# A change to a kernel

A Trainium2 kernel in raw Bass. Each change is traced through the code before it is run; then its result is given, and at the end why.

## The inputs

From the reference program:

~~~python
kernel_name = 'mk_conv_seq_d4_conv_nchw192_r2_d48526'
~~~

The reference program's inputs, by name, type and shape:

~~~text
x: float32 [4, 96, 64, 64]
L0_conv_norm_w: float32 [96]
L0_conv_norm_b: float32 [96]
L0_conv_w_in: float32 [192, 96]
L0_conv_ssm_in_w: float32 [192, 96]
L0_conv_x_proj_w: float32 [4, 24, 96]
L0_conv_dt_w: float32 [4, 96, 8]
L0_conv_dt_b: float32 [4, 96]
L0_conv_A_logs: float32 [384, 8]
L0_conv_Ds: float32 [384]
L0_conv_out_norm_w: float32 [96]
L0_conv_out_norm_b: float32 [96]
L0_conv_ssm_out_w: float32 [96, 96]
L0_conv_w_out: float32 [96, 96]
L1_conv_norm1_g: float32 [96]
L1_conv_norm1_b: float32 [96]
L1_conv_w_sed: float32 [16, 96, 96]
L1_conv_proj_w: float32 [96, 96]
L1_conv_proj_b: float32 [96]
L1_conv_norm2_g: float32 [96]
L1_conv_norm2_b: float32 [96]
L1_conv_fc1_w: float32 [96, 384]
L1_conv_fc1_b: float32 [384]
L1_conv_fc2_w: float32 [384, 96]
L1_conv_fc2_b: float32 [96]
L2_conv_bn_gamma: float32 [96]
L2_conv_bn_beta: float32 [96]
L2_conv_qkv_w: float32 [288, 96]
L2_conv_qkv_b: float32 [288]
L2_conv_dm_w: float32 [49, 32, 7, 7]
L2_conv_dm_b: float32 [49]
L2_conv_rel_bias: float32 [49, 6]
L2_conv_proj_w: float32 [96, 96]
L2_conv_proj_b: float32 [96]
L2_conv_c1_w: float32 [384, 96]
L2_conv_c1_b: float32 [384]
L2_conv_c2_w: float32 [96, 384]
L2_conv_c2_b: float32 [96]
L3_conv_x_proj_weight: float32 [4, 38, 96]
L3_conv_dt_projs_weight: float32 [4, 96, 6]
L3_conv_dt_projs_bias: float32 [4, 96]
L3_conv_A_logs: float32 [384, 16]
L3_conv_Ds: float32 [384]
L3_conv_ln_g: float32 [1, 96, 1, 1]
L3_conv_ln_b: float32 [1, 96, 1, 1]
~~~

## The kernel

This version passes the check below. Parts that the changes do not touch are left out, as marked.

~~~python
from contextlib import ExitStack
import numpy as np
import concourse.bass as bass
from concourse import mybir
ALU = mybir.AluOpType
ACT = mybir.ActivationFunctionType
AX_X = mybir.AxisListType.X
F32 = mybir.dt.float32
F32R = mybir.dt.float32r
HL = ("high", "low")
LN_EXP = "natural_log_exp_and_others"
B, C, H, W = 4, 96, 64, 64
HW = H * W
T = B * HW
N = 512
TILES = T // N
EPS = 1e-5
VAR_SCALE = 2.0 ** -12
# ... lines 19 to 25 stand in the diff
        sem = lambda name: ctx.enter_context(nc.semaphore(name))
        center = sb("l0_center", [C, C])
        mean_w = sb("l0_mean_w", [C, C])
        w_in1 = sb("l0_w_in1", [C, C])
        ssm_in = sb("l0_ssm_in", [C, 2 * C])
# ... lines 31 to 68 stand in the diff
            "centered", "squared", "var", "lnvar", "rstd", "normed", "xn"))
# ... lines 70 to 93 stand in the diff
                sp_.dma_start(dst, src).then_inc(s_w, 16)
            for b in range(B):
                sp_.dma_start(X[:, b * HW:(b + 1) * HW], x[b]).then_inc(s_x[b], 16)
        @block.tensor
        def _(pe):
            pe.wait_ge(s_w, 16 * len(weights))
            pe.matmul(banks[0:C, 0, 0:2 * C], w_in1[:], ssm_in[:], start=True, stop=True).then_inc(s_setup, 1)
# ... lines 101 to 107 stand in the diff
                    pe.wait_ge(s_y, n - SLOTS + 1)
                    mm = pe.matmul(p_c[:, 0, :], center[:], a[:, n % SLOTS, :], start=True, stop=True)
                if n < TILES:
                    pe.wait_ge(s_x[n // (TILES // B)], 16)
# ... lines 112 to 144 stand in the diff
                pe.wait_ge(s_silu, m + 1)
                if m:
                    pe.wait_ge(s_lo, m)
                    pe.wait_ge(s_bcp, m)
                pe.matmul(p_bcd, w_bcd[:], a[:, m % SLOTS, :], start=True, stop=True).then_inc(s_bcd, 1)
# ... lines 150 to 187 stand in the diff
            all_steps(step, project)
        @block.scalar
        def _(act):
# ... lines 191 to 205 stand in the diff
                for j in range(GROUP):
                    m = GROUP * g + j
                    p_z, p_g, p_u = p_in[j % 2]
                    act.wait_ge(s_in, 3 * m + 1)
                    if m >= SLOTS:
# ... lines 211 to 263 stand in the diff
            dve.memset(bc_split[:].bitcast(F32), 0.0)
            dve.memset(eps[:, 1:2], 0.5 * float(np.log(VAR_SCALE)))
            dve.memset(eps[:, 0:1], EPS * VAR_SCALE).then_inc(s_const, 1)
            dve.wait_ge(s_setup, 1)
            dve.tensor_copy(w_u[:], banks[0:C, 0, 0:2 * C]).then_inc(s_setup_cp, 1)
# ... lines 269 to 275 stand in the diff
            def normalise(n):
                part = parts_of(n)
                dve.wait_ge(s_rstd, n + 1)
                if n:
                    dve.wait_ge(s_xn, min(n, TILES))
# ... lines 281 to 295 stand in the diff
            def rank_low(m):
                dve.wait_ge(s_hi, m + 1)
                dve.tensor_tensor(split[2 * KR:3 * KR, m % 2, :], p_bcd[0:KR], split[0:KR, m % 2, :],
                                  ALU.subtract).then_inc(s_lo, 1)
            def bc_product(m):
                dve.wait_ge(s_bs, m + 1)
                if m:
                    dve.wait_ge(s_blo, m)
                dve.tensor_tensor(bcp[:], p_bcd[96:128], bs[96:128], ALU.mult).then_inc(s_bcp, 1)
# ... lines 305 to 401 stand in the diff
    xp = w["L0_conv_x_proj_w"]
    per_direction = lambda a: np.reshape(a, (K, C)).T
    rank = xp[:, :R].reshape(K * R, C).T
    b_rows, c_rows = (xp[:, R + j * S:R + (j + 1) * S].reshape(K * S, C).T for j in range(2))
    dt_rank = np.zeros((K, R, K, C), np.float32)
    pick = np.zeros((3, K, S, K, C), np.float32)
    for k in range(K):
        dt_rank[k, :, k] = w["L0_conv_dt_w"][k].T
        pick[0:2, k, :, k] = 1
    return {
        "center": np.eye(C, dtype=np.float32) - np.float32(1 / C),
        "mean_w": np.full((C, C), 1 / C, np.float32),
        "w_in1": w["L0_conv_w_in"][:C],
# ... lines 415 to 427 stand in the diff
        if len(a) == 1:
            return a
        h = len(a) // 2
        return np.concatenate([conj(a[:h]), -a[h:]])
    def mult(a, b):
        if len(a) == 1:
            return a * b
        h = len(a) // 2
        a1, a2, b1, b2 = a[:h], a[h:], b[:h], b[h:]
        return np.concatenate([mult(a1, b1) - mult(conj(b2), a2), mult(b2, a1) + mult(a2, conj(b1))])
    eye = np.eye(16, dtype=np.float32)
    return [[int(mult(eye[i], eye[i ^ k])[k]) for k in range(16)] for i in range(16)]
def sedenion_block(nc, w, X):
    P = 16
    HALVES = T // P // N
    HT = TILES // HALVES
# ... lines 444 to 447 left out
    with ExitStack() as ctx:
        sb = lambda name, shape, dt=F32: ctx.enter_context(nc.sbuf_tensor(name, shape, dt))
        sem = lambda name: ctx.enter_context(nc.semaphore(name))
# ... lines 451 to 458 left out
        cols = sb("l1_cols", [C, 6])
        fc1_b = sb("l1_fc1_b", [128, FB])
        eps = sb("l1_eps", [C, 2])
        s_w, s_const = sem("l1_weights"), sem("l1_constants")
        a_sems = [sem("l1a_" + n) for n in ("xc", "xsq", "var", "lnvar", "rstd", "xhat", "normed", "xn_high", "xn_low",
                                            "weights_high")]
        b_sems = [sem("l1b_" + n) for n in ("y", "gelu_y", "projected", "x1_written", "xc", "xsq", "var", "lnvar",
                                            "rstd", "xhat", "h_in", "fc1", "gelu_h", "fc2", "x_written",
                                            "h_in_high", "h_in_low", "h_high", "h_low")]
        for half in range(HALVES):
            with ExitStack() as part:
                sb = lambda name, shape, dt=F32: part.enter_context(nc.sbuf_tensor(name, shape, dt))
                ps = lambda name, shape: part.enter_context(nc.psum_tensor(name, shape, F32))
                if half == 0:
# ... lines 473 to 475 left out
                    weights = [(center[:], w["center"]), (mean_w[:], w["mean_w"]), (cols[:], w["cols"]),
# ... lines 477 to 508 left out
                    def step(t, q, ahead):
                        if ahead >= 3:
                            center_tile(t + 3, (q + 3) % DEPTH)
                        if ahead >= 1:
                            var_tile(t + 1, (q + 1) % DEPTH)
# ... lines 514 to 520 left out
                def _(act):
# ... lines 522 to 524 left out
                    def step(t, q, ahead):
                        if ahead >= 2:
                            square_tile(t + 2, (q + 2) % DEPTH)
                        act.wait_ge(s_var, t + 1)
                        act.activation(rstd[:, q, :], p_var[q][:], ACT.Ln, bias=eps[:, 0:1], scale=VAR_SCALE).then_inc(s_lnv, 1)
                        act.wait_ge(s_lnv, t + 1)
                        act.activation(rstd[:, q, :], rstd[:, q, :], ACT.Exp, bias=eps[:, 1:2], scale=-0.5).then_inc(s_rstd, 1)
                    act.preload_act_table_set(LN_EXP)
                    act.wait_ge(s_const, 1)
# ... lines 534 to 542 left out
                def _(dve):
                    def step(t, q, ahead):
                        dve.wait_ge(s_rstd, t + 1)
                        dve.tensor_tensor(xhat[:, q % 2, :], p_xc[q][:], rstd[:, q, :], ALU.mult).then_inc(s_xhat, 1)
                        dve.wait_ge(s_xhat, t + 1 + XHAT0)
                        dve.wait_ge(s_lo, rows * (t - 1) + LO0)
                        dve.tensor_scalar(normed[:, q % 2, :], xhat[:, q % 2, :], cols[:, 0:1], cols[:, 1:2],
                                          ALU.mult, ALU.add).then_inc(s_normed, 1)
                        dve.wait_ge(s_normed, t + 1)
                        for v in range(rows):
                            dve.tensor_copy(by_place(xn[0], rows * (t - half * HT) + v), tokens(q, v)).then_inc(s_hi, 1)
                    if half == 0:
                        dve.sem_inc(s_xhat, XHAT0)
                        dve.memset(eps[:, 1:2], 0.5 * float(np.log(VAR_SCALE)))
                        dve.memset(eps[:, 0:1], EPS * VAR_SCALE).then_inc(s_const, 1)
# ... lines 558 to 561 left out
                        dve.tensor_scalar(w_neg[0][:], w_pos[0][:], -1.0, None, ALU.mult).then_inc(s_const, 1)
                    all_tiles(dve, step)
                @block.gpsimd
                def _(pool):
                    def step(t, q, ahead):
                        for v in range(rows):
                            pool.wait_ge(s_hi, rows * t + v + 1)
                            pool.nop(nofuse=True)
                            pool.tensor_tensor(by_place(xn[1], rows * (t - half * HT) + v), tokens(q, v),
                                               by_place(xn[0], rows * (t - half * HT) + v), ALU.subtract).then_inc(s_lo, 1)
                    if half == 0:
# ... lines 573 to 575 left out
                        for low, full, high in ((w_pos[1], w_sed, w_pos[0]), (w_neg[1], w_pos[0], w_sed),
                                                (w_fc1[1], fc1, w_fc1[0]), (w_fc2[1], fc2, w_fc2[0])):
                            pool.tensor_tensor(low[:], full[:], high[:], ALU.subtract)
                    all_tiles(pool, step)
            with ExitStack() as part:
                sb = lambda name, shape, dt=F32: part.enter_context(nc.sbuf_tensor(name, shape, dt))
                ps = lambda name, shape: part.enter_context(nc.psum_tensor(name, shape, F32))
# ... lines 583 to 595 left out
                (s_y, s_gy, s_pr, s_x1, s_xc, s_xsq, s_var, s_lnv, s_rstd, s_xhat, s_hin, s_fc1, s_h, s_fc2, s_out,
# ... lines 597 to 599 left out
                def _(pe):
# ... lines 601 to 604 left out
                    def product(k, i):
                        weight = w_pos if SIGNS[i][k] > 0 else w_neg
                        mm = three_passes(p_y[k % 2][:], [part[:, i ^ k, :] for part in weight],
                                          [part[:, i, :] for part in xn], i == 0, i == P - 1)
                        if i == P - 1:
                            mm.then_inc(s_y, 1)
                    def project(tile):
                        pe.wait_ge(s_gy, tile + 1)
                        pe.wait_ge(s_out, tile - 1 + OUT0)
                        pe.matmul(p_x1[:], w_proj[:], act_y[:], start=True, stop=True).then_inc(s_pr, 1)
                    def centered(tile, par):
                        pe.wait_ge(s_x1, tile + 1)
                        pe.matmul(p_xc[:], center[:], x1[:, par, :], start=True, stop=True).then_inc(s_xc, 1)
                    def variance(tile):
                        pe.wait_ge(s_xsq, tile + 1)
                        pe.matmul(p_var[:], mean_w[:], xsq[:], start=True, stop=True).then_inc(s_var, 1)
# ... lines 621 to 625 left out
                    def mlp_out(tile):
                        for f in range(FB):
                            pe.wait_ge(s_h_lo, FB * tile + f + 1)
                            mm = three_passes(p_out[:], [part[:, f, :] for part in w_fc2],
                                              [part[:, f, :] for part in h_hl], f == 0, f == FB - 1)
                        mm.then_inc(s_fc2, 1)
                    for k in range(P + 2):
                        before, before2 = half * P + k - 1, half * P + k - 2
                        for i in range(P):
                            if k < P:
                                product(k, i)
                            if 0 < k <= P:
                                if i == 1:
                                    project(before)
                                if i == 6:
                                    centered(before, (k - 1) % 2)
# ... lines 642 to 668 left out
                def _(dve):
# ... lines 670 to 681 left out
                    def normalise(tile):
                        dve.wait_ge(s_rstd, tile + 1)
                        dve.tensor_tensor(h_in[:], p_xc[:], rstd[:], ALU.mult).then_inc(s_xhat, 1)
                        dve.wait_ge(s_xhat, tile + 1)
                        dve.tensor_scalar(h_in[:], h_in[:], cols[:, 3:4], cols[:, 4:5],
                                          ALU.mult, ALU.add).then_inc(s_hin, 1)
                        dve.wait_ge(s_hin, tile + 1)
                        dve.tensor_copy(h_in_hl[0][:], h_in[:]).then_inc(s_in_hi, 1)
                    def write_x(k, tile):
                        dve.wait_ge(s_fc2, tile + 1)
                        dve.scalar_tensor_tensor(x_place(k), as_x(p_out[:]), cols[:, 5:6], as_x(x1[:, k % 2, :]),
                                                 ALU.add, ALU.add).then_inc(s_out, 1)
# ... lines 694 to 727 left out
HEADS, HD, WIN = 6, 16, 7
# ... lines 729 to 737 left out
def attention_qkv(nc, w, X, qkv_d, v_d, x_d):
    QK = 2
    with ExitStack() as ctx:
        sb = lambda name, shape, dt=F32: ctx.enter_context(nc.sbuf_tensor(name, shape, dt))
        ps = lambda name, shape: ctx.enter_context(nc.psum_tensor(name, shape, F32))
        sem = lambda name: ctx.enter_context(nc.semaphore(name))
        w_qkv = sb("l2a_w_qkv", [C, 3, C])
        cols = sb("l2a_cols", [C, 8])
        stats = sb("l2a_stats", [C, TILES, 6])
        moments = sb("l2a_moments", [C, 2])
        bias = sb("l2a_bias", [C, 3])
# ... lines 749 to 758 left out
        s_xn, s_mm, s_qk, s_hi, s_lo, s_v = (sem("l2a_" + n) for n in (
# ... lines 760 to 797 left out
        def _(pe):
            def qkv(t, par, first=False):
# ... lines 800 to 803 left out
                for g in range(3):
                    mm = pe.matmul(p_qkv[par][g][:], w_qkv[:, g, :], xn[:, par, :], start=True, stop=True)
# ... lines 806 to 891 left out
def attention_heads(nc, w, qkv_d, v_d, o_d):
    SHIFTS, GROUPS = 4, 2
    CH = 2 * HD
    CP = 8
    HALVES = 2
    HP_PAIRS = PAIRS // HALVES
    CHUNKS = HP_PAIRS // CP
# ... lines 899 to 919 left out
    with ExitStack() as ctx:
        sb = lambda name, shape, dt=F32: ctx.enter_context(nc.sbuf_tensor(name, shape, dt))
        ps = lambda name, shape: ctx.enter_context(nc.psum_tensor(name, shape, F32))
        sem = lambda name: ctx.enter_context(nc.semaphore(name))
# ... lines 924 to 941 left out
        s_w, s_o = sem("l2b_weights"), sem("l2b_o_stored")
        s_img = [sem(f"l2b_img{i}_loaded") for i in range(2)]
        s_v = [sem(f"l2b_v{i}_loaded") for i in range(2)]
        s_bias, s_this, s_conv, s_log, s_turn, s_peak, s_sub, s_exp = (sem("l2b_" + n) for n in (
            "bias", "this_bias", "conv", "logits", "turned", "peak", "shifted", "exp"))
        s_tot, s_rcp, s_vcp, s_pp, s_pv, s_sum, s_osum = (sem("l2b_" + n) for n in (
# ... lines 948 to 1027 left out
        def _(pe):
            def conv(j, n, first=False):
# ... lines 1030 to 1036 left out
                for at, (w_part, x_part, g, dx) in enumerate(passes):
                    row = 2 * CP * ch + SHIFTS * g
                    mm = pe.matmul(p_conv[n % 2][:], w_conv[w_part][:, g, dx, :],
# ... lines 1040 to 1042 left out
            def turn(j, half, g, first=False):
                if not first:
                    pe.wait_ge(s_sub, j * TURNS + max(g - 2, 0))
                for x in range(XT):
                    mm = pe.transpose(p_turn[g % 3][:, x].rearrange("q r t -> q (r t)"),
# ... lines 1048 to 1060 left out
        def _(act):
            def bias(j, head):
# ... lines 1063 to 1172 left out
        def _(pool):
            def scale(j, half):
# ... lines 1175 to 1198 left out
def attention_out(nc, w, X, o_d, x_d):
# ... lines 1200 to 1203 left out
    with ExitStack() as ctx:
        sb = lambda name, shape, dt=F32: ctx.enter_context(nc.sbuf_tensor(name, shape, dt))
        ps = lambda name, shape: ctx.enter_context(nc.psum_tensor(name, shape, F32))
        sem = lambda name: ctx.enter_context(nc.semaphore(name))
# ... lines 1208 to 1213 left out
        cols = sb("l2c_cols", [C, 2])
# ... lines 1215 to 1223 left out
        s_pr, s_x1, s_x1_hi, s_x1_lo, s_c1, s_h, s_h_hi, s_h_lo, s_c2, s_out = (sem("l2c_" + n) for n in (
# ... lines 1225 to 1246 left out
        def _(pe):
# ... lines 1248 to 1251 left out
            def step(t, q, project, mlp_in, mlp_out, load, image):
# ... lines 1253 to 1269 left out
                if mlp_out:
                    pe.wait_ge(s_out, t - 1 + OUT0)
                    for f in range(FB):
                        pe.wait_ge(s_h_lo, FB * t + f + 1 + HLO0)
                        mm = three_passes(p_out[par][:], [part[:, f, :] for part in w_c2],
# ... lines 1275 to 1283 left out
            def step(t, q, project, mlp_in, mlp_out, load, image):
                if mlp_in:
                    for f in range(FB):
                        act.wait_ge(s_c1, FB * (t + 1) + f + 1 + C10)
                        act.wait_ge(s_h_lo, FB * (t - 1) + f + 1 + HLO0)
                        act.activation(h[:, 1 - q % 2, f, :], p_h[f][:], ACT.Gelu, bias=c1_b[:, f:f + 1]).then_inc(s_h, 1)
# ... lines 1290 to 1329 left out
            def step(t, q, project, mlp_in, mlp_out, load, image):
                par = q % 2
                if project:
                    pool.wait_ge(s_x1_hi, t + 3)
                    pool.tensor_tensor(x1_hl[1][:, par, :], x1[:, (q + 2) % KEEP, :], x1_hl[0][:, par, :], ALU.subtract).then_inc(s_x1_lo, 1)
                if mlp_in:
                    for f in range(FB):
                        pool.wait_ge(s_h_hi, FB * (t + 1) + f + 1)
                        pool.tensor_tensor(h_hl[1][:, 1 - par, f, :], h[:, 1 - par, f, :], h_hl[0][:, 1 - par, f, :],
                                           ALU.subtract).then_inc(s_h_lo, 1)
            pool.sem_inc(s_h_lo, HLO0)
            all_tiles(pool, step)
def local_attention_layout(w):
# ... lines 1343 to 1346 left out
    scale = np.where(is_q, np.float32(HD ** -0.5), np.float32(1)).astype(np.float32)
# ... lines 1348 to 1354 left out
    return {
# ... lines 1356 to 1359 left out
        "dm_b": np.tile(g["dm_b"], 2)[:, None],
        "rel_b": np.tile(g["rel_bias"], (2, 1)),
# ... lines 1362 to 1367 left out
def selective_scan(nc, w, X, du_d):
    K, S, R, DL = 4, 16, 6, 8
    G = C // DL
    Q = 48
    PARTS = C // Q
    CHUNKS = HW // N
# ... lines 1374 to 1379 left out
    BUS = 3
    RING = 8
    ON_POOL = (5, 11)
# ... lines 1383 to 1385 left out
    GRP = [(i % YT) * YJ + i // YT for i in range(G)]
    with ExitStack() as ctx:
        sb = lambda name, shape, dt=F32: ctx.enter_context(nc.sbuf_tensor(name, shape, dt))
        ps = lambda name, shape: ctx.enter_context(nc.psum_tensor(name, shape, F32))
        sem = lambda name: ctx.enter_context(nc.semaphore(name))
        xp_dt = sb("l3_xp_dt", [R, K, C])
        dt_w = sb("l3_dt_w", [R, K, C])
        w_dt = sb("l3_w_dt", [C, K, C])
        w_rep = sb("l3_w_rep", [C, K, 2, 128])
        pick = sb("l3_pick", [C, Q // DL, 128], F32R)
# ... lines 1396 to 1401 left out
        cols = sb("l3_cols", [C, 2 * K])
        d_sum = sb("l3_d_sum", [C, 1])
# ... lines 1404 to 1425 left out
        p_bc = ps("l3_p_bc", [128, N])
        s_w, s_setup, s_setup_cp, s_a, s_xt = (sem("l3_" + n) for n in (
            "weights", "setup_mm", "setup_copied", "a", "xt_written"))
        s_dt, s_abs, s_relu, s_exp, s_onee, s_kept, s_log = (sem("l3_" + n) for n in (
            "dt_mm", "dt_abs", "dt_relu", "dt_exp", "one_plus_e", "e_kept", "log_of_one_plus_e"))
# ... lines 1431 to 1437 left out
        s_rep, s_da, s_bu, s_h, s_hc, s_ymm, s_ysum, s_y = (sem("l3_" + n) for n in (
            "delta_replicated", "da", "bu", "h", "hc", "y_triple", "y_whole", "y_taken"))
# ... lines 1440 to 1517 left out
            def step(n, par, more):
                for i in range(RING, G):
                    replicate_du(n, par, i)
                if more:
                    sp_.wait_ge(s_rep, G * n)
                    sp_.nop(nofuse=True)
                    restack(n + 1, 1 - par)
                    store_du(n + 1, 1 - par)
                    for i in range(RING):
                        replicate_du(n + 1, 1 - par, i)
# ... lines 1528 to 1544 left out
            def dt_mm(m, b, k, c, copied):
                pe.wait_ge(s_lo, m + LO0)
                pe.nop(nofuse=True)
                pe.wait_ge(s_ccp, copied + CCP0)
                pe.nop(nofuse=True)
                pe.matmul(p_bc[0:C, :], w_dt[:, k, :], u_of(b, k, c), start=True, stop=True).then_inc(s_dt, 1)
# ... lines 1551 to 1696 left out
            def b_copy(m, par):
                act.wait_ge(s_b, m + 1)
                act.nop(nofuse=True)
                act.wait_ge(s_pbu, len(ON_POOL) * m + PBU0)
                act.nop(nofuse=True)
                act.activation(b_sb[:], p_b[par][:], ACT.Copy).then_inc(s_bcp, 1)
# ... lines 1703 to 1797 left out
            def step(b, n, k, c, par, n1, n2, before):
                if k == 0 and isinstance(c, int) and c == CHUNKS - 1:
                    pool.wait_ge(s_xt, CHUNKS * b + CHUNKS)
                    pool.nop(nofuse=True)
                for i in range(G):
                    if i + BU_AHEAD in ON_POOL:
                        times_b(n, i + BU_AHEAD, par)
                    if n1 and i == 2:
                        delta_u(n + 1, *n1)
                    times_c(n, i, par)
# ... lines 1808 to 1846 left out
            def step(b, n, k, c, par, n1, n2, before):
                for i in range(G):
                    if i < G - 1 and i + 1 not in ON_POOL:
                        times_b(n, i + 1, par)
                    if i == G - 1 and n1:
                        times_b(n + 1, 0, 1 - par)
                    scan(n, k, c, i, par)
# ... lines 1854 to 1856 left out
def channel_norm_out(nc, w, X, out):
    DEPTH = 4
    ST = 2 * N
    with ExitStack() as ctx:
        sb = lambda name, shape, dt=F32: ctx.enter_context(nc.sbuf_tensor(name, shape, dt))
        ps = lambda name, shape: ctx.enter_context(nc.psum_tensor(name, shape, F32))
        sem = lambda name: ctx.enter_context(nc.semaphore(name))
        center = sb("l3n_center", [C, C])
        mean_w = sb("l3n_mean_w", [C, C])
        cols = sb("l3n_cols", [C, 2])
# ... lines 1867 to 1873 left out
        s_w, s_const, s_xc, s_xsq, s_var, s_lnv, s_rstd, s_xhat, s_res = (sem("l3n_" + n) for n in (
            "weights", "constants", "xc", "xsq", "var", "lnvar", "rstd", "xhat", "result"))
# ... lines 1876 to 1906 left out
            def step(t, q, ahead):
                if ahead >= 3:
                    center_tile(t + 3, (q + 3) % DEPTH)
                if ahead >= 1:
                    var_tile(t + 1, (q + 1) % DEPTH)
# ... lines 1912 to 1921 left out
            def step(t, q, ahead):
                if ahead >= 2:
                    square_tile(t + 2, (q + 2) % DEPTH)
                act.wait_ge(s_var, t + 1)
                act.activation(rstd[:, q, :], p_var[q][:], ACT.Ln, bias=eps[:, 0:1], scale=WIDE_VAR_SCALE).then_inc(s_lnv, 1)
                act.wait_ge(s_lnv, t + 1)
                act.activation(rstd[:, q, :], rstd[:, q, :], ACT.Exp, bias=eps[:, 1:2], scale=-0.5).then_inc(s_rstd, 1)
# ... lines 1929 to 1935 left out
            def step(t, q, ahead):
                dve.wait_ge(s_rstd, t + 1)
                dve.tensor_tensor(xhat[:, q % 2, :], p_xc[q][:], rstd[:, q, :], ALU.mult).then_inc(s_xhat, 1)
                dve.wait_ge(s_xhat, t + 1 + XHAT0)
                if q % 2 == 0:
                    dve.wait_ge(s_store[q // 2], 4 * (t - q) + STORE0)
                dve.tensor_scalar(result[:, q // 2, q % 2 * N:(q % 2 + 1) * N], xhat[:, q % 2, :],
                                  cols[:, 0:1], cols[:, 1:2], ALU.mult, ALU.add).then_inc(s_res, 1)
# ... lines 1944 to 1950 left out
def selective_scan_layout(w):
    g = {n[len("L3_conv_"):]: a for n, a in w.items() if n.startswith("L3_conv_")}
    K, S, R, DL, Q = 4, 16, 6, 8, 48
    G = C // DL
    xp = g["x_proj_weight"]
    bc = xp[:, R:].reshape(K, 2, S, 1, C)
    pick = np.zeros((C // Q, Q, Q // DL, S, DL), np.float32)
# ... lines 1958 to 1989 left out
def build(nc, x, w, out):
# ... lines 1991 to 1995 left out
    with ExitStack() as ctx:
        X = ctx.enter_context(nc.sbuf_tensor("x_front", [C, T], F32))
# ... lines 1998 to 2015 left out
        return nc.dram_tensor(name, a.shape, mybir.dt.from_np(a.dtype), kind="ExternalInput").ap()
# ... lines 2017 to 2023 left out
~~~

## The check

Each version is built for the chip and then run in the instruction-level simulator with its race detector on. The run must end, and the outputs must be finite and agree with the reference within bounds. A version can fail by a data race, a semaphore race, a deadlock, NaN or inf, wrong values, a read of memory that it has not written, or a refusal by the build. The simulator fills memory that was never written with NaN and refuses most reads of bytes that still belong to an earlier tile.

## Change 1, to the kernel above

~~~diff
--- before.py
+++ after.py
@@ -19,7 +19,8 @@
 WIDE_VAR_SCALE = 2.0 ** -46
 def gated_ssm_block(nc, x, w, X):
     K, S, R = 4, 8, 8
-    GROUP, SLOTS = 4, 8
+    CHUNKS = K * C // 128
+    GROUP, SLOTS, GATE_SLOTS = 4, 8, 10
     KR, KS = K * R, K * S
     with ExitStack() as ctx:
         sb = lambda name, shape, dt=F32: ctx.enter_context(nc.sbuf_tensor(name, shape, dt))
@@ -31,38 +32,38 @@
         w_u = sb("l0_w_u", [C, 2 * C])
         w_g = sb("l0_w_g", [C, C])
         w_bcd = sb("l0_w_bcd", [C, 128])
-        w_dt = sb("l0_w_dt", [3 * KR, K, C], F32R)
-        pick = sb("l0_pick", [3 * KS, K, C], F32R)
+        w_dt = sb("l0_w_dt", [3 * KR, CHUNKS, 128], F32R)
+        pick = sb("l0_pick", [3 * KS, CHUNKS, 128], F32R)
+        fold = sb("l0_fold", [128, CHUNKS, C])
         w_so = sb("l0_w_so", [C, C])
         w_o = sb("l0_w_o", [C, C])
-        cols = sb("l0_cols", [C, 12])
+        cols = sb("l0_cols", [C, 8])
+        dt_bias = sb("l0_dt_bias", [128, CHUNKS])
         d_sum = sb("l0_d_sum", [C, 1])
         eps = sb("l0_eps", [C, 2])
         a = sb("l0_a", [C, SLOTS, N])
         z = sb("l0_z", [C, SLOTS, N])
-        sg = sb("l0_sg", [C, SLOTS, N])
+        sg = sb("l0_sg", [C, GATE_SLOTS, N])
         sq = sb("l0_sq", [C, 2, N])
         rstd = sb("l0_rstd", [C, 2, N])
         nrm = sb("l0_nrm", [C, 2, N])
-        yz = sb("l0_yz", [C, N])
+        yz = sb("l0_yz", [C, 2, N])
         sgated = sb("l0_sgated", [C, N])
         split = sb("l0_split", [3 * KR, 2, N], F32R)
         bs = sb("l0_bs", [128, N])
         bcp = sb("l0_bcp", [KS, N])
         bc_split = sb("l0_bc_split", [3 * KS, 2, N], F32R)
-        log_part = sb("l0_log_part", [C, K, N])
-        dt = sb("l0_dt", [C, 2, K, N])
-        gain = sb("l0_gain", [C, K, N])
-        half_sum = sb("l0_half_sum", [C, 2, N])
-        whole_sum = sb("l0_whole_sum", [C, 2, N])
-        dt_full = gain[0:3 * KR, 0, 0:K * C].rearrange("p (k c) -> p k c", k=K)
-        pick_full = gain[0:3 * KS, 1, 0:K * C].rearrange("p (k c) -> p k c", k=K)
+        log_part = sb("l0_log_part", [128, CHUNKS, N])
+        dt = sb("l0_dt", [128, 2, CHUNKS, N])
+        gain = sb("l0_gain", [128, CHUNKS, N])
+        dt_full = gain[0:3 * KR, 0, 0:CHUNKS * 128].rearrange("p (k c) -> p k c", k=CHUNKS)
+        pick_full = gain[0:3 * KS, 1, 0:CHUNKS * 128].rearrange("p (k c) -> p k c", k=CHUNKS)
         banks = ctx.enter_context(nc.psum_tensor("l0_p", [128, 8, N], F32))
         p_c, p_v = banks[0:C, 0:2, :], banks[0:C, 2:4, :]
         p_s, p_o = banks[0:C, 2, :], banks[0:C, 3, :]
         p_in = [[banks[0:C, i, :] for i in which] for which in ((0, 1, 2), (3, 4, 5))]
-        p_dt = [banks[0:C, 4 + i, :] for i in range(2)]
-        p_bcd, p_bc = banks[:, 6, :], banks[0:C, 7, :]
+        p_chunk = [banks[:, 4 + i, :] for i in range(CHUNKS)]
+        p_sum, p_bcd = banks[0:C, 4, :], banks[:, 7, :]
         s_w, s_x = sem("l0_weights"), [sem(f"l0_x{b}_loaded") for b in range(B)]
         s_setup, s_setup_cp, s_const = sem("l0_setup_mm"), sem("l0_setup_copied"), sem("l0_constants")
         s_c, s_sq, s_v, s_ln, s_rstd, s_nrm, s_xn = (sem("l0_" + n) for n in (
@@ -70,24 +71,25 @@
         s_in, s_z, s_silu = sem("l0_in_mm"), sem("l0_z_and_gate"), sem("l0_xss")
         s_bcd, s_hi, s_lo, s_bs, s_bcp, s_bhi, s_blo = (sem("l0_" + n) for n in (
             "bcd_mm", "rank_high", "rank_low", "b_copied", "bc_product", "bc_high", "bc_low"))
-        s_dtm, s_abs, s_exp, s_log, s_mx, s_dt, s_bcm, s_gain, s_sum, s_y = (sem("l0_" + n) for n in (
-            "dt_mm", "dt_abs", "dt_exp", "dt_log", "dt_relu", "dt", "bc_mm", "gain", "gain_sums", "y"))
+        s_dtm, s_relu, s_abs, s_exp, s_log, s_dt, s_bcm, s_gain, s_sum, s_y = (sem("l0_" + n) for n in (
+            "dt_mm", "dt_relu", "dt_abs", "dt_exp", "dt_log", "dt", "bc_mm", "gain", "gain_sums", "y"))
         s_ya, s_yz, s_s, s_sgd, s_o, s_out = (sem("l0_" + n) for n in (
             "y_affine", "y_times_z", "s_mm", "s_gated", "o_mm", "x_written"))
         block = ctx.enter_context(nc.Block())
         weights = [(center[:], w["center"]), (mean_w[:], w["mean_w"]), (w_in1[:], w["w_in1"]),
                    (ssm_in[:], w["ssm_in_T"]), (w_g[:], w["w_g_T"]), (w_bcd[:], w["w_bcd_T"]),
-                   (dt_full, w["dt_rank"]), (pick_full, w["pick"]),
-                   (w_so[:], w["ssm_out_T"]), (w_o[:], w["w_out_T"]), (cols[:], w["cols"])]
+                   (dt_full, w["dt_rank"]), (pick_full, w["pick"]), (fold[:], w["fold"]),
+                   (w_so[:], w["ssm_out_T"]), (w_o[:], w["w_out_T"]), (cols[:], w["cols"]),
+                   (dt_bias[:], w["dt_bias"])]
         def tile(m):
             return slice(m * N, (m + 1) * N)
         def parts_of(n):
             return slice(0 if n >= SLOTS else 1, 2 if n < TILES else 1)
         def all_steps(step, silu_group):
-            for t in range(-2, TILES + 2):
+            for t in range(-2, TILES + 3):
                 if t % GROUP == GROUP - 2 and t + 2 < TILES:
                     silu_group((t + 2) // GROUP)
-                step(t, t >= 0 and t < TILES, t + 1 >= 0 and t + 1 < TILES, t + 2 < TILES, t >= 2)
+                step(t, 0 <= t < TILES, 0 <= t + 1 < TILES, t + 2 < TILES, t + 6 < TILES + SLOTS, t >= 3)
         @block.sync
         def _(sp_):
             for dst, src in weights:
@@ -101,7 +103,7 @@
             pe.wait_ge(s_setup_cp, 3)
             def centered(n):
                 if n >= GROUP and n % GROUP == 0 and n <= TILES:
-                    pe.wait_ge(s_silu, n)
+                    pe.wait_ge(s_silu, n - 1)
                 elif n:
                     pe.wait_ge(s_nrm, n)
                 if n >= SLOTS:
@@ -112,33 +114,29 @@
                     mm = pe.matmul(p_c[:, 1, :], center[:], X[:, tile(n)], start=True, stop=True)
                 mm.then_inc(s_c, 1)
             def variance(n):
+                if n >= GROUP and n % GROUP == 0 and n <= TILES:
+                    pe.wait_ge(s_silu, n)
+                if n > SLOTS + 1:
+                    pe.wait_ge(s_sgd, n - SLOTS - 1)
+                    pe.wait_ge(s_out, n - SLOTS - 1)
                 pe.wait_ge(s_sq, n + 1)
-                if n > SLOTS:
-                    pe.wait_ge(s_sgd, n - SLOTS)
-                    pe.wait_ge(s_out, n - SLOTS)
                 for part in range(*parts_of(n).indices(2)):
                     mm = pe.matmul(p_v[:, part, :], mean_w[:], sq[:, part, :], start=True, stop=True)
                 mm.then_inc(s_v, 1)
-            def s_mm(m):
-                pe.wait_ge(s_yz, m + 1)
-                pe.matmul(p_s, w_so[:], yz[:], start=True, stop=True).then_inc(s_s, 1)
-            def o_mm(m):
-                pe.wait_ge(s_sgd, m + 1)
-                pe.matmul(p_o, w_o[:], sgated[:], start=True, stop=True).then_inc(s_o, 1)
             def project(g):
                 for j in range(GROUP):
                     m = GROUP * g + j
-                    pe.wait_ge(s_xn, m + 1)
                     if j == 0:
                         pe.wait_ge(s_nrm, m + GROUP)
                         if g > 1:
-                            pe.wait_ge(s_sgd, m - GROUP)
+                            pe.wait_ge(s_sgd, m - GROUP - 1)
                     elif j == 1 and g:
                         if g > 1:
-                            pe.wait_ge(s_out, GROUP * g - GROUP)
-                        pe.wait_ge(s_mx, K * (GROUP * g - 1))
+                            pe.wait_ge(s_out, GROUP * g - GROUP - 1)
+                        pe.wait_ge(s_y, GROUP * g - 2)
                     elif j >= 2:
                         pe.wait_ge(s_silu, m - 1)
+                    pe.wait_ge(s_xn, m + 1)
                     for out, weight in zip(p_in[j % 2], (w_u[:, C:2 * C], w_g[:], w_u[:, 0:C])):
                         pe.matmul(out, weight, a[:, m % SLOTS, :], start=True, stop=True).then_inc(s_in, 1)
             def bcd(m):
@@ -150,38 +148,54 @@
             def dt_mm(m, k):
                 if k == 0:
                     pe.wait_ge(s_lo, m + 1)
-                if m or k >= 2:
-                    pe.wait_ge(s_mx, K * m + k - 1)
-                pe.matmul(p_dt[k % 2], w_dt[:, k, :], split[:, m % 2, :], start=True, stop=True).then_inc(s_dtm, 1)
+                    if m >= 2:
+                        pe.wait_ge(s_y, m - 1)
+                    if m > 0 and m % GROUP == GROUP - 1 and m + 5 <= TILES:
+                        pe.wait_ge(s_silu, m + 5)
+                pe.matmul(p_chunk[k], w_dt[:, k, :], split[:, m % 2, :], start=True, stop=True).then_inc(s_dtm, 1)
             def bc_mm(m, k):
                 if k == 0:
                     pe.wait_ge(s_blo, m + 1)
-                if m or k:
-                    pe.wait_ge(s_gain, K * m + k)
-                pe.matmul(p_bc, pick[:, k, :], bc_split[:, m % 2, :], start=True, stop=True).then_inc(s_bcm, 1)
-            def step(t, of_t, of_next, of_second, gated):
-                centered(t + 6)
-                if of_t:
-                    bc_mm(t, 0)
+                if m + 1 < TILES:
+                    pe.wait_ge(s_abs, CHUNKS * (m + 1) + k + 1)
+                elif k == 0:
+                    pe.wait_ge(s_y, m)
+                pe.matmul(p_chunk[k], pick[:, k, :], bc_split[:, m % 2, :], start=True, stop=True).then_inc(s_bcm, 1)
+            def sum_mm(m):
+                for k in range(CHUNKS):
+                    pe.wait_ge(s_gain, CHUNKS * m + k + 1)
+                    mm = pe.matmul(p_sum, fold[:, k, :], gain[:, k, :], start=k == 0, stop=k == CHUNKS - 1)
+                mm.then_inc(s_sum, 1)
+            def s_mm(m):
+                pe.wait_ge(s_yz, m + 1)
+                if m < TILES - 1:
+                    pe.wait_ge(s_ln, m + 10)
+                else:
+                    pe.wait_ge(s_sgd, m)
+                    pe.wait_ge(s_out, m)
+                pe.matmul(p_s, w_so[:], yz[:, m % 2, :], start=True, stop=True).then_inc(s_s, 1)
+            def o_mm(m):
+                pe.wait_ge(s_sgd, m + 1)
+                pe.matmul(p_o, w_o[:], sgated[:], start=True, stop=True).then_inc(s_o, 1)
+            def step(t, of_t, of_next, of_second, norms, gated):
+                if norms:
+                    centered(t + 6)
                 if of_next:
-                    dt_mm(t + 1, 0)
-                    dt_mm(t + 1, 1)
-                if of_t:
-                    bc_mm(t, 1)
-                variance(t + 6)
-                if of_next:
-                    dt_mm(t + 1, 2)
-                    dt_mm(t + 1, 3)
-                if of_t:
-                    bc_mm(t, 2)
-                if gated:
-                    s_mm(t - 2)
+                    for k in range(CHUNKS):
+                        dt_mm(t + 1, k)
                 if of_second:
                     bcd(t + 2)
+                if norms:
+                    variance(t + 6)
                 if of_t:
-                    bc_mm(t, 3)
+                    for k in range(CHUNKS):
+                        bc_mm(t, k)
                 if gated:
-                    o_mm(t - 2)
+                    s_mm(t - 3)
+                if of_t:
+                    sum_mm(t)
+                if gated:
+                    o_mm(t - 3)
             for n in range(GROUP):
                 centered(n)
                 variance(n)
@@ -191,15 +205,15 @@
             def square(n):
                 part = parts_of(n)
                 act.wait_ge(s_c, n + 1)
-                if n:
-                    act.wait_ge(s_v, n)
                 act.activation(sq[:, part], p_c[:, part], ACT.Square).then_inc(s_sq, 1)
-            def inverse_std(n):
+            def var_ln(n):
                 part = parts_of(n)
                 act.wait_ge(s_v, n + 1)
                 if n:
                     act.wait_ge(s_nrm, n)
                 act.activation(rstd[:, part], p_v[:, part], ACT.Ln, bias=eps[:, 0:1], scale=VAR_SCALE).then_inc(s_ln, 1)
+            def var_exp(n):
+                part = parts_of(n)
                 act.wait_ge(s_ln, n + 1)
                 act.activation(rstd[:, part], rstd[:, part], ACT.Exp, bias=eps[:, 1:2], scale=-0.5).then_inc(s_rstd, 1)
             def silus(g):
@@ -211,53 +225,56 @@
                         act.wait_ge(s_yz, m - SLOTS + 1)
                     act.activation(z[:, m % SLOTS, :], p_z, ACT.Silu).then_inc(s_z, 1)
                     act.wait_ge(s_in, 3 * m + 2)
-                    if m >= SLOTS:
-                        act.wait_ge(s_sgd, m - SLOTS + 1)
-                    act.activation(sg[:, m % SLOTS, :], p_g, ACT.Silu).then_inc(s_z, 1)
+                    if m >= GATE_SLOTS:
+                        act.wait_ge(s_sgd, m - GATE_SLOTS + 1)
+                    act.activation(sg[:, m % GATE_SLOTS, :], p_g, ACT.Silu).then_inc(s_z, 1)
                     act.wait_ge(s_in, 3 * m + 3)
                     act.activation(a[:, m % SLOTS, :], p_u, ACT.Silu).then_inc(s_silu, 1)
                 act.preload_act_table_set(LN_EXP)
-            def rank_high_and_b(m):
+            def rank_high(m):
                 act.wait_ge(s_bcd, m + 1)
                 if m >= 2:
-                    act.wait_ge(s_dtm, K * (m - 1))
+                    act.wait_ge(s_dtm, CHUNKS * (m - 1))
                 act.activation(split[0:2 * KR, m % 2, :], p_bcd[0:2 * KR], ACT.Copy).then_inc(s_hi, 1)
+            def b_copy(m):
+                act.wait_ge(s_bcd, m + 1)
                 if m:
                     act.wait_ge(s_bcp, m)
                 act.activation(bs[96:128], p_bcd[64:96], ACT.Copy).then_inc(s_bs, 1)
             def dt_abs(m, k):
-                act.wait_ge(s_dtm, K * m + k + 1)
+                act.wait_ge(s_relu, CHUNKS * m + k + 1)
                 if m:
-                    act.wait_ge(s_dt, 2 * (m - 1) + k // 2 + 1)
-                act.activation(log_part[:, k, :], p_dt[k % 2], ACT.Abs, bias=cols[:, 4 + k:5 + k]).then_inc(s_abs, 1)
-            def dt_exp(m, half):
-                act.wait_ge(s_abs, K * m + 2 * half + 2)
-                of = log_part[:, 2 * half:2 * half + 2, :]
-                act.activation(of, of, ACT.Exp, scale=-1.0).then_inc(s_exp, 1)
-            def dt_log(m, half):
-                act.wait_ge(s_exp, 2 * m + half + 1)
-                of = log_part[:, 2 * half:2 * half + 2, :]
-                act.activation(of, of, ACT.Ln, bias=1.0).then_inc(s_log, 1)
-            def step(t, of_t, of_next, of_second, gated):
-                square(t + 6)
+                    act.wait_ge(s_dt, CHUNKS * (m - 1) + k + 1)
+                act.activation(log_part[:, k, :], p_chunk[k], ACT.Abs, bias=dt_bias[:, k:k + 1]).then_inc(s_abs, 1)
+            def dt_exp(m):
+                act.wait_ge(s_abs, CHUNKS * (m + 1))
+                act.activation(log_part[:], log_part[:], ACT.Exp, scale=-1.0).then_inc(s_exp, 1)
+            def dt_log(m):
+                act.wait_ge(s_exp, m + 1)
+                act.activation(log_part[:], log_part[:], ACT.Ln, bias=1.0).then_inc(s_log, 1)
+            def step(t, of_t, of_next, of_second, norms, gated):
+                if norms:
+                    square(t + 6)
                 if of_next:
-                    dt_abs(t + 1, 0)
-                    dt_abs(t + 1, 1)
-                    dt_exp(t + 1, 0)
-                inverse_std(t + 6)
+                    for k in range(CHUNKS):
+                        dt_abs(t + 1, k)
+                if norms:
+                    var_ln(t + 6)
                 if of_next:
-                    dt_abs(t + 1, 2)
-                    dt_abs(t + 1, 3)
-                    dt_log(t + 1, 0)
-                    dt_exp(t + 1, 1)
-                    dt_log(t + 1, 1)
+                    dt_exp(t + 1)
+                if norms:
+                    var_exp(t + 6)
                 if of_second:
-                    rank_high_and_b(t + 2)
+                    rank_high(t + 2)
+                    b_copy(t + 2)
+                if of_next:
+                    dt_log(t + 1)
             act.preload_act_table_set(LN_EXP)
             act.wait_ge(s_const, 1)
             for n in range(GROUP):
                 square(n)
-                inverse_std(n)
+                var_ln(n)
+                var_exp(n)
             all_steps(step, silus)
         @block.vector
         def _(dve):
@@ -269,7 +286,7 @@
             dve.wait_ge(s_w, 16 * len(weights))
             dve.tensor_copy(pick[:], pick_full).then_inc(s_setup_cp, 1)
             dve.tensor_copy(w_dt[:], dt_full).then_inc(s_const, 1)
-            dve.tensor_reduce(d_sum[:], cols[:, 8:12], AX_X, ALU.add).then_inc(s_const, 1)
+            dve.tensor_reduce(d_sum[:], cols[:, 4:8], AX_X, ALU.add).then_inc(s_const, 1)
             dve.wait_ge(s_const, 3)
             dve.tensor_tensor(w_dt[KR:2 * KR], dt_full[KR:2 * KR], w_dt[KR:2 * KR], ALU.subtract).then_inc(s_setup_cp, 1)
             dve.wait_ge(s_setup_cp, 3)
@@ -281,15 +298,11 @@
                 if n > SLOTS:
                     dve.wait_ge(s_ya, n - SLOTS)
                 dve.tensor_tensor(nrm[:, part], p_c[:, part], rstd[:, part], ALU.mult).then_inc(s_nrm, 1)
-            def times_z(m):
-                dve.wait_ge(s_ya, m + 1)
-                dve.wait_ge(s_z, 2 * m + 1)
-                dve.tensor_tensor(yz[:], yz[:], z[:, m % SLOTS, :], ALU.mult).then_inc(s_yz, 1)
             def gate(m):
                 dve.wait_ge(s_s, m + 1)
                 if m:
                     dve.wait_ge(s_o, m)
-                dve.tensor_tensor(sgated[:], p_s, sg[:, m % SLOTS, :], ALU.mult).then_inc(s_sgd, 1)
+                dve.tensor_tensor(sgated[:], p_s, sg[:, m % GATE_SLOTS, :], ALU.mult).then_inc(s_sgd, 1)
             def write_x(m):
                 dve.wait_ge(s_o, m + 1)
                 dve.tensor_tensor(X[:, tile(m)], p_o, X[:, tile(m)], ALU.add).then_inc(s_out, 1)
@@ -305,97 +318,85 @@
             def bc_high(m):
                 dve.wait_ge(s_bcp, m + 1)
                 if m >= 2:
-                    dve.wait_ge(s_bcm, K * (m - 1))
+                    dve.wait_ge(s_bcm, CHUNKS * (m - 1))
                 dve.tensor_copy(bc_split[0:KS, m % 2, :], bcp[:]).then_inc(s_bhi, 1)
-            def bc_low(m):
-                dve.wait_ge(s_bhi, m + 1)
-                dve.tensor_tensor(bc_split[KS:2 * KS, m % 2, :], bcp[:], bc_split[0:KS, m % 2, :], ALU.subtract).then_inc(s_blo, 1)
             def relu(m, k):
-                dve.wait_ge(s_abs, K * m + k + 1)
+                dve.wait_ge(s_dtm, CHUNKS * m + k + 1)
                 if m >= 2:
-                    dve.wait_ge(s_gain, K * (m - 2) + k + 1)
-                dve.tensor_scalar(dt[:, m % 2, k, :], p_dt[k % 2], cols[:, 4 + k:5 + k], 0.0, ALU.add, ALU.max).then_inc(s_mx, 1)
+                    dve.wait_ge(s_gain, CHUNKS * (m - 2) + k + 1)
+                dve.tensor_scalar(dt[:, m % 2, k, :], p_chunk[k], dt_bias[:, k:k + 1], 0.0, ALU.add, ALU.max).then_inc(s_relu, 1)
             def gains(m, k):
-                dve.wait_ge(s_bcm, K * m + k + 1)
-                dve.wait_ge(s_dt, 2 * m + k // 2 + 1)
+                dve.wait_ge(s_bcm, CHUNKS * m + k + 1)
+                dve.wait_ge(s_dt, CHUNKS * m + k + 1)
                 if m:
-                    dve.wait_ge(s_sum, 3 * (m - 1) + 1 + k // 2)
-                dve.tensor_tensor(gain[:, k, :], p_bc, dt[:, m % 2, k, :], ALU.mult).then_inc(s_gain, 1)
+                    dve.wait_ge(s_sum, m)
+                dve.tensor_tensor(gain[:, k, :], p_chunk[k], dt[:, m % 2, k, :], ALU.mult).then_inc(s_gain, 1)
             def y_of(m):
-                dve.wait_ge(s_sum, 3 * m + 3)
-                dve.scalar_tensor_tensor(a[:, m % SLOTS, :], whole_sum[:, m % 2, :], d_sum[:], a[:, m % SLOTS, :],
+                dve.wait_ge(s_sum, m + 1)
+                dve.scalar_tensor_tensor(a[:, m % SLOTS, :], p_sum, d_sum[:], a[:, m % SLOTS, :],
                                          ALU.add, ALU.mult).then_inc(s_y, 1)
-            def step(t, of_t, of_next, of_second, gated):
-                if of_t:
-                    gains(t, 0)
+            def step(t, of_t, of_next, of_second, norms, gated):
                 if of_next:
+                    for k in range(CHUNKS):
+                        relu(t + 1, k)
                     bc_high(t + 1)
                 if of_t:
-                    gains(t, 1)
-                if of_next:
-                    relu(t + 1, 0)
-                    bc_low(t + 1)
-                    relu(t + 1, 1)
-                normalise(t + 6)
-                if of_next:
-                    relu(t + 1, 2)
-                    relu(t + 1, 3)
-                if of_t:
-                    gains(t, 2)
-                if t >= 1 and t <= TILES:
-                    y_of(t - 1)
+                    for k in range(CHUNKS):
+                        gains(t, k)
                 if gated:
-                    times_z(t - 2)
-                if of_t:
-                    gains(t, 3)
-                if gated:
-                    gate(t - 2)
+                    gate(t - 3)
+                if norms:
+                    normalise(t + 6)
                 if of_second:
                     rank_low(t + 2)
+                if of_t:
+                    y_of(t)
+                if of_second:
                     bc_product(t + 2)
                 if gated:
-                    write_x(t - 2)
+                    write_x(t - 3)
             for n in range(GROUP):
                 normalise(n)
             all_steps(step, lambda g: None)
         @block.gpsimd
         def _(pool):
-            def affine(n):
+            def affine_x(n):
                 pool.wait_ge(s_nrm, n + 1)
-                if n < TILES:
-                    pool.tensor_scalar(a[:, n % SLOTS, :], nrm[:, 1, :], cols[:, 0:1], cols[:, 1:2],
-                                       ALU.mult, ALU.add).then_inc(s_xn, 1)
-                if n >= SLOTS:
-                    if n > SLOTS:
-                        pool.wait_ge(s_s, n - SLOTS)
-                    pool.tensor_scalar(yz[:], nrm[:, 0, :], cols[:, 2:3], cols[:, 3:4], ALU.mult, ALU.add).then_inc(s_ya, 1)
-            def add_log(m, half):
-                pool.wait_ge(s_log, 2 * m + half + 1)
-                pool.wait_ge(s_mx, K * m + 2 * half + 2)
-                of = dt[:, m % 2, 2 * half:2 * half + 2, :]
-                pool.tensor_tensor(of, of, log_part[:, 2 * half:2 * half + 2, :], ALU.add).then_inc(s_dt, 1)
-            def add_gains(m, part):
-                if m:
-                    pool.wait_ge(s_sum, 3 * m)
-                pool.wait_ge(s_gain, K * m + 2 * part + 2)
-                pool.tensor_tensor(half_sum[:, part, :], gain[:, 2 * part, :], gain[:, 2 * part + 1, :],
-                                   ALU.add).then_inc(s_sum, 1)
-            def step(t, of_t, of_next, of_second, gated):
-                if of_t:
-                    add_gains(t, 0)
-                affine(t + 6)
+                pool.tensor_scalar(a[:, n % SLOTS, :], nrm[:, 1, :], cols[:, 0:1], cols[:, 1:2],
+                                   ALU.mult, ALU.add).then_inc(s_xn, 1)
+            def affine_y(m):
+                pool.wait_ge(s_nrm, m + SLOTS + 1)
+                if m >= 2:
+                    pool.wait_ge(s_s, m - 1)
+                pool.tensor_scalar(yz[:, m % 2, :], nrm[:, 0, :], cols[:, 2:3], cols[:, 3:4], ALU.mult, ALU.add).then_inc(s_ya, 1)
+            def times_z(m):
+                pool.wait_ge(s_ya, m + 1)
+                pool.wait_ge(s_z, 2 * m + 1)
+                pool.tensor_tensor(yz[:, m % 2, :], yz[:, m % 2, :], z[:, m % SLOTS, :], ALU.mult).then_inc(s_yz, 1)
+            def bc_low(m):
+                pool.wait_ge(s_bhi, m + 1)
+                pool.tensor_tensor(bc_split[KS:2 * KS, m % 2, :], bcp[:], bc_split[0:KS, m % 2, :], ALU.subtract).then_inc(s_blo, 1)
+            def add_log(m, k):
+                pool.wait_ge(s_log, m + 1)
+                of = dt[:, m % 2, k, :]
+                pool.tensor_tensor(of, of, log_part[:, k, :], ALU.add).then_inc(s_dt, 1)
+            def step(t, of_t, of_next, of_second, norms, gated):
+                y_norm = norms and t >= 2
+                if of_next:
+                    bc_low(t + 1)
+                if t + 6 < TILES:
+                    affine_x(t + 6)
+                if y_norm:
+                    affine_y(t - 2)
                 if of_next:
                     add_log(t + 1, 0)
-                if of_t:
-                    add_gains(t, 1)
-                    pool.wait_ge(s_sum, 3 * t + 2)
-                    if t >= 2:
-                        pool.wait_ge(s_y, t - 1)
-                    pool.tensor_tensor(whole_sum[:, t % 2, :], half_sum[:, 0, :], half_sum[:, 1, :], ALU.add).then_inc(s_sum, 1)
+                    add_log(t + 1, 1)
+                if y_norm:
+                    times_z(t - 2)
                 if of_next:
-                    add_log(t + 1, 1)
+                    add_log(t + 1, 2)
             for n in range(GROUP):
-                affine(n)
+                affine_x(n)
             all_steps(step, lambda g: None)
 def gated_ssm_layout(w):
     K, S, R = 4, 8, 8
@@ -415,13 +416,15 @@
         "ssm_in_T": w["L0_conv_ssm_in_w"].T,
         "w_g_T": w["L0_conv_w_in"][C:].T,
         "w_bcd_T": np.concatenate([rank, rank, b_rows, c_rows], 1),
-        "dt_rank": np.concatenate([dt_rank.reshape(K * R, K, C)] * 3),
-        "pick": pick.reshape(3 * K * S, K, C),
+        "dt_rank": np.concatenate([dt_rank.reshape(K * R, 3, 128)] * 3),
+        "pick": pick.reshape(3 * K * S, 3, 128),
+        "fold": np.tile(np.eye(C, dtype=np.float32), (K, 1)).reshape(3, 128, C).transpose(1, 0, 2),
         "ssm_out_T": w["L0_conv_ssm_out_w"].T,
         "w_out_T": w["L0_conv_w_out"].T,
         "cols": np.concatenate([w["L0_conv_norm_w"][:, None], w["L0_conv_norm_b"][:, None],
                                 w["L0_conv_out_norm_w"][:, None], w["L0_conv_out_norm_b"][:, None],
-                                per_direction(w["L0_conv_dt_b"]), per_direction(w["L0_conv_Ds"])], 1),
+                                per_direction(w["L0_conv_Ds"])], 1),
+        "dt_bias": np.reshape(w["L0_conv_dt_b"], (3, 128)).T,
     }
 def sedenion_signs():
     def conj(a):
~~~

### Trace

**1. Hunks in order.**
- Constants: `CHUNKS = 384 // 128 = 3`, `GATE_SLOTS = 10`.
- SBUF: `w_dt` and `pick` become [96, 3, 128]. New are `fold` and `dt_bias`. `cols` has 8 columns, `sg` 10 slots, `yz` 2 slots. `log_part`, `dt` and `gain` take 128 partitions × 3 chunks. `half_sum` and `whole_sum` go.
- PSUM: `p_chunk` = banks 4, 5, 6; `p_sum` = bank 4; `p_bcd` = bank 7. Unchanged: `p_c` 0–1, `p_v` 2–3, `p_s` 2, `p_o` 3, `p_in` (0,1,2) and (3,4,5).
- Semaphores: `s_mx` becomes `s_relu`. Two weight DMAs are added.
- `all_steps`: t runs −2..34; `norms` holds for t < 34, `gated` for t ≥ 3.
- PE: waits of `centered`, `variance`, `project`, `dt_mm`, `bc_mm`, `s_mm` change; `sum_mm` is new.
- ACT: `square` loses its `s_v` wait; `inverse_std` is split; `dt_abs` now follows `relu`.
- DVE: `times_z` and `bc_low` leave; `y_of` reads `p_sum`.
- Pool: gains `times_z` and `bc_low`, loses `add_gains`.
- Layout: `dt_rank`, `pick`, `fold`, `dt_bias` reshaped.

**2. Layout and operands.** The flat index k·96+c is cut into 3×128. Row r of the tiled identity is `eye[r % 96]`, so `fold[p, j, :]` sums the four directions. `dt_bias[p, j]` is flat element j·128+p. `d_sum` reads `cols[:, 4:8]`, now Ds. Pool's new operands are all SBUF. Each DVE instruction has one PSUM input. Pool's `bc_low` has inputs at partition 0 and output at partition 32; the Trainium skill does not say this is refused. SBUF shrinks by 20 KiB (4 from `gain`, `log_part` 2, `dt` 4, sums 8, less) against +6 KiB for `sg` and `yz`; corrected sum: freed 2+4+2+8 = 16 KiB, added about 7.5 KiB, so the total falls.

**3. Removed wait in `square(n)`: is `sq` overwritten while `variance(n-1)` reads it?** `square(n)` waits `s_c ≥ n+1`, and `centered(n)` is issued after `variance(n-1)` on PE. The Trainium skill, "PSUM — Partial Sum Buffer", states that matmuls start and complete in program order. Closed. That order is used below.

**4. `centered(n)` with `s_silu ≥ n-1`.** For n = 4, tiles 0..2 have left PSUM. Banks 0–1 belong to j = 0 and 2, and tile 3 uses banks 3–5. `variance(4)` writes bank 3 and waits `s_silu ≥ 4`. The missing `s_nrm ≥ 4` was already waited in `project(0)` at j = 0.

**5. Bank 4 in one step: `dt_mm(t+1,0)`, `bc_mm(t,0)`, `sum_mm(t)`.**
- `dt_mm(m,0)` waits `s_y ≥ m-1`, which is `y_of(m-2)`, the last `p_sum` reader. Chunks 1 and 2 were read by `gains(m-2,k)`, which `sum_mm(m-2)` waited for.
- m = 1: `bc_mm` has not yet run, so the previous content is `dt_mm(0,k)`. Its readers are `relu(0,k)` and `dt_abs(0,k)`. This is a suspicion, taken up in step 6.
- `relu` then `dt_abs` are ordered by `s_relu`. `bc_mm(m,k)` waits `s_abs ≥ 3(m+1)+k+1`. For m = 31 it waits `s_y ≥ 31`.
- `sum_mm` writes bank 4 after `s_gain ≥ 3m+1`. `gains(m,1)` reads bank 5, a different bank.

**6. `dt_mm(1,k)` in step 0 against `dt_abs(0,k)` of step −1.** PE waits before it:
- `centered(6)` waits `s_nrm ≥ 6`, which is `normalise(5)`. That waits `s_rstd ≥ 6`, which is `var_exp(5)` in ACT step −1.
- ACT order in step −1 is `square(5)`, `dt_abs(0,0..2)`, `var_ln(5)`, `dt_exp(0)`, `var_exp(5)`.
- `dt_exp(0)` holds `act.wait_ge(s_abs, CHUNKS * (m + 1))` = 3, so all three reads completed before `var_exp(5)` issued.
- `dt_abs` waited on `s_relu`, so the DVE reads are also done. Closed by that wait.

**7. `project(g)` at t = 4g−2 against banks.**
- j = 0 waits `s_nrm ≥ 4g+4`, the `normalise(t+5)` of step t−1. For g = 1 that is 8, from step 1. It also waits `s_sgd ≥ 4g-5`, `gate(4g-6)`, and step t−1 gates t−4 = 4g−7... corrected: t−1−3 = 4g−6, so it matches.
- j = 1 waits `s_out ≥ 4g-5` and `s_y ≥ 4g-2`, which is `y_of(t-1)`. Banks 3–5 are free.
- Afterwards `dt_mm(m = t+1 = 4g-1)` needs tile 4g+3 read, `s_silu ≥ m+5`. For m = 27 that is 32, covered by `m + 5 <= TILES`.
- g = 0: the first `dt_mm(0)` follows `variance(4)`, which waited `s_silu ≥ 4`.
- Slot overwrite of `a`: `affine_x(n)` follows `normalise(n)`, which follows `centered(n)` reading the slot.

**8. Banks 2 and 3.** `variance(n = t+6)` waits `s_sgd, s_out ≥ t-3`, the gate and write of tile t−4 from step t−1. `s_mm(m = t-3)` waits `s_ln ≥ m+10 = t+7`, which is `var_ln(t+6)`. For m = 30 this is 40, and `s_ln` reaches 40 at n = 39 (t = 33). m = 31 uses the else branch. `o_mm` follows `s_mm` in order.

**9. Deadlock within step t.** DVE order: `relu`, `bc_high(t+1)`, `gains(t)`, `gate`, `normalise`, `rank_low`, `y_of`.
- `gains(t)` needs `bc_mm(t)`, which follows `variance(t+6)` (needs `square`) and needs `dt_abs(t+1)` (needs `relu`, and `s_dt` from pool step t−1). All are earlier.
- `gate(t-3)` needs `s_mm`, which needs `times_z(t-3)` from pool step t−1. That needs `s_z ≥ 2(t-3)+1`, long met.
- `sum_mm` needs only `gains`. `write_x` needs `o_mm`, after `gate`.
- `silus(g)`: `s_yz ≥ m-7`, at most 4g−4 = `times_z(t-3)` from step t−1. `s_sgd ≥ m-9`, at most 4g−6, met.
- `bcd(t+2)` waits `s_lo, s_bcp ≥ t+2` from step t−1. No cycle.

**10. SBUF reuse.**
- `add_log(m,k)` drops `s_mx`; the chain `relu` → `dt_abs` → `dt_exp` → `dt_log` replaces it.
- `dt_abs(m,k)` waits `s_dt` for `add_log(m-1,k)`. `relu` waits `gains(m-2,k)`. `gains(m)` waits `s_sum ≥ m`.
- `bcp`: `bc_product(m)` waits `s_blo ≥ m`, pool's read. `bc_low(m)` writes its slot after `bc_high(m)`, which waited `s_bcm ≥ 3(m-1)`.
- `yz`: `affine_y(m)` waits `s_s ≥ m-1`; `times_z` waits `s_ya`.
- `nrm`: `normalise(n)` waits `s_ya ≥ n-8` and `s_xn`.
- `y_of(m)` rewrites `a` after `bcd(m)`, earlier on PE than `sum_mm(m)`. `centered(m+8)` waits `s_y ≥ m+1`.

**11. Bank 7, ACT against DVE.** `rank_low(m)` reads `p_bcd[0:32]` after `s_hi`, while `b_copy(m)` reads `p_bcd[64:96]` unordered with it. These are different quadrants; the same page states those may be accessed together. `bc_product` waits `s_bs`, and `bcd(m+1)` waits `s_bcp`.

**12. Forecast.** No certain fault was found. The riskiest new access is `dt_mm(1,k)` overwriting banks 4–6, closed by `act.wait_ge(s_abs, CHUNKS * (m + 1))` through `s_rstd` and `s_nrm`. Residual risks are the reliance on PE order for `sq` and the pool operand placement in `bc_low`. A pass is expected.

Verdict before the run: it passes the check (chance of passing: 72 in 100).

### Result

The version failed with a data race.

~~~text
RaceCondition: Serialization hazard (Pool instruction with Q7 core 2 writing SBUF partitions 32-47 then Pool instruction with Q7 core 0 writing SBUF partitions 32-47): the earlier instruction is Pool instruction #10 and engine Pool is only synchronized with Pool instructions through #9 when the current instruction issues; two Q7 cores both reading, or both writing, the same 16 SBUF partitions at the same time can corrupt data and hang the Pool engine (seen on trn2 hardware). Make the Pool engine wait for the earlier instruction's completion before it issues the current one.
Earlier instruction:
I-3895 :  PL TensorScalarPtr wait:S[l0_normed]>=5 out=[dt.float32@l0_a_set+2048:[[4096, 96], [1, 512]]] in=[dt.float32@l0_nrm_set+512:[[1024, 96], [1, 512]], dt.float32@l0_cols_set:[[8, 96], [1, 1]], dt.float32@l0_cols_set+1:[[8, 96], [1, 1]]] op0=AluOpType.mult reverse0=False op1=AluOpType.add reverse1=False apply_transpose=False is_tensor_scalar_addr=False is_scalar_tensor_tensor=False is_tensor_tensor_scan=False negate_second_output=False  update:S[l0_xn]++1
Current instruction:
I-3897 :  PL TensorTensor wait:S[l0_bc_high]>=1 out=[dt.float32r@l0_bc_split_set+32768:[[1024, 32], [1, 512]]] in=[dt.float32@l0_bcp_set:[[512, 32], [1, 512]], dt.float32r@l0_bc_split_set:[[1024, 32], [1, 512]]] op=AluOpType.subtract  update:S[l0_bc_low]++1
~~~

## Trying a fix

Pool instruction #10, waiting `l0_normed` >= 5, is `affine_x(4)` of step -2: its 96 partitions give partitions 32-47 to Q7 core 2. The current instruction, waiting `l0_bc_high` >= 1, is `bc_low(0)` of step -1. Its output `bc_split[KS:2 * KS]` starts at partition 32, and cores count from there, so core 0 writes 32-47. `normalise(4)` vouches only for `s_xn` >= 4, which is #9. Moving `bc_low` from DVE to Pool set it off. The same slip recurs: `add_log(m - 1, 2)` precedes each later `bc_low(m)`, and `affine_x`, `affine_y` or `add_log` follows it. This repair puts completion waits on both sides. Inside `bc_low` they cover every call and keep the work on Pool: `s_xn` >= 5 for m = 0, `s_dt` >= 3m otherwise, then `s_blo` >= m + 1.

~~~diff
--- before.py
+++ after.py
@@ -375,6 +375,11 @@
                 pool.tensor_tensor(yz[:, m % 2, :], yz[:, m % 2, :], z[:, m % SLOTS, :], ALU.mult).then_inc(s_yz, 1)
             def bc_low(m):
+                if m:
+                    pool.wait_ge(s_dt, CHUNKS * m)
+                else:
+                    pool.wait_ge(s_xn, GROUP + 1)
                 pool.wait_ge(s_bhi, m + 1)
                 pool.tensor_tensor(bc_split[KS:2 * KS, m % 2, :], bcp[:], bc_split[0:KS, m % 2, :], ALU.subtract).then_inc(s_blo, 1)
+                pool.wait_ge(s_blo, m + 1)
             def add_log(m, k):
                 pool.wait_ge(s_log, m + 1)
~~~

Every Pool instruction that starts its output at partition 32 now stands between two completed neighbours; all others in the block start at partition 0. The counts are exact: five `affine_x` before `bc_low(0)`, and `add_log(m - 1, 2)` is the last Pool instruction before `bc_low(m)`. The new waits name only earlier Pool work, so they add no cycle, and they use no space. The remaining risk is a second fault elsewhere in this large change that the first one hid. Chance of passing: 84 in 100.

The patched version passed the check.

The run confirms that the two waits order `bc_low` against its Pool neighbours; the patched version was not run on a chip. It cures the fault, keeps `bc_low` on Pool and gives up its overlap with both neighbours. No run tested either wait alone. "`affine_x`, `affine_y` or `add_log` follows it": `add_log` never follows directly. "two completed neighbours": only the earlier one is complete; `bc_low` itself completes before the later one issues.

## Why change 1 failed

The rule comes from the message: two Q7 cores may not both read, or both write, the same 16 SBUF partitions at once. Here both write, in different tensors. The Trainium skill, "GPSIMD Engine Reference", states that consecutive Pool instructions are no barrier between cores. Before the change `bc_low` ran on DVE, so no Pool write of this block was shifted. The message reports corruption and hangs on trn2; this kernel was not run on a chip.

The trace in hindsight. Step 2 reached the line and asked only whether the build accepts "inputs at partition 0 and output at partition 32", not which core writes which partitions.

Step 10 checked `bc_low` against `bc_high`, `bc_product` and `s_bcm`, which concern its own tensors, and never against its Pool neighbours. Step 12 listed the placement as residual risk without tracing it.

The printed code showed it: `bc_low` is the only Pool instruction of this block whose output and inputs start on different partitions, and it opens the Pool step with only `pool.wait_ge(s_bhi, m + 1)`. The patched version waits on both sides of it.

Two corrections to step 2: the added space is 4 KiB (`sg`) + 2 KiB (`yz`) + 1152 bytes (`fold`), about 7.1 KiB, not 7.5. DVE instructions have at most one PSUM input; `bc_high` has none.

To carry over. When an instruction moves to Pool, count the Q7 cores from the start partition of each SBUF operand. Look among the Pool instructions before and after it, in any tensor, for one in which a different core reads the partitions that it reads, or writes those that it writes. Check that a completion wait separates each such pair, since program order does not order the Q7 cores.
